# The grouped form's silu(gate) × up product moves from the Pool engine to the Vector engine, one F tile later

A Trainium2 kernel in raw Bass, reviewed for correctness before it was run.

## The reference

~~~python
import numpy as np
import jax
import jax.numpy as jnp
def _softmax(x, axis=-1):
    return jax.nn.softmax(x, axis=axis)
def _gelu(x):
    return jax.nn.gelu(x, approximate=True)
def _silu(x):
    return jax.nn.silu(x)
def _sigmoid(x):
    return jax.nn.sigmoid(x)
def _layernorm(x, axis=-1, eps=1e-05):
    m = jnp.mean(x, axis=axis, keepdims=True)
    v = jnp.var(x, axis=axis, keepdims=True)
    return (x - m) / jnp.sqrt(v + eps)
def _scatter_add(tgt, idx, src, axis=0):
    return tgt.at[idx].add(src)
def _segment_sum(src, seg, n):
    return jax.ops.segment_sum(src, seg, n)
kernel_name = 'mk_adaln_ffn_d1_seqx_r8_1b8680'
def setup_inputs(seed: int=0):
    np.random.seed(seed)
    _w = jnp.asarray
    def _rec_inputs():
        import jax
        import jax.numpy as jnp
        _rk = jax.random.key(seed)
        x = -0.000125 + 0.9999 * jax.random.normal(jax.random.fold_in(_rk, 1), (128, 32, 512), jnp.float32)
        _lenS = 32 - jax.random.randint(jax.random.fold_in(_rk, 7), (128,), 0, max(1, 32 // 4) + 1, jnp.int32)
        _lenS2 = 32 - jax.random.randint(jax.random.fold_in(_rk, 8), (128,), 0, max(1, 32 // 4) + 1, jnp.int32)
        itok_B_0_23 = jax.random.randint(jax.random.fold_in(_rk, 11), (128,), 0, 24, jnp.int32)
        return (x, itok_B_0_23)
    x, itok_B_0_23 = _rec_inputs()
    def _L0_cond_setup():
        import jax, jax.numpy as jnp
        import numpy as np
        R = 16
        ALPHA = 32
        SCALING = ALPHA / R
        SLOTS = 32
        IN_F = 512
        OUT_F = 512
        B, T = (8, 128)
        key = jax.random.key(seed)
        k1, k2, k3, k4, k5, k6 = jax.random.split(key, 6)
        x = jax.random.normal(k1, (B, T, IN_F), dtype=jnp.float32)
        adapter_mapping = jax.random.randint(k2, (B,), 0, SLOTS, dtype=jnp.int32)
        W = jax.random.normal(k3, (OUT_F, IN_F), dtype=jnp.float32) * 0.02
        b = jax.random.normal(k4, (OUT_F,), dtype=jnp.float32) * 0.02
        lora_As = jax.random.normal(k5, (SLOTS, IN_F, R), dtype=jnp.float32) * 0.02
        lora_Bs = jax.random.normal(k6, (SLOTS, R, OUT_F), dtype=jnp.float32) * 0.02
        return {'x': x, 'adapter_mapping': adapter_mapping, 'W': W, 'b': b, 'lora_As': lora_As, 'lora_Bs': lora_Bs}
    _L0_cond_all = _L0_cond_setup()
    _L0_cond_in = {k: v for k, v in _L0_cond_all.items() if k in ('W', 'b', 'lora_As', 'lora_Bs')}
    del _L0_cond_all
    def _L0_ffn_setup():
        import jax, jax.numpy as jnp
        import numpy as np
        HIDDEN = 512
        INTER = 1376
        GROUP = 128
        B, S = (4, 256)
        NIB = jnp.uint32(15)
        def _pack_rows(nib):
            r = nib.reshape(-1, 8, nib.shape[-1])
            shifts = (jnp.arange(8, dtype=jnp.uint32) * 4)[None, :, None]
            return jnp.sum(r << shifts, axis=1, dtype=jnp.uint32)
        def _pack_cols(nib):
            r = nib.reshape(nib.shape[0], -1, 8)
            shifts = (jnp.arange(8, dtype=jnp.uint32) * 4)[None, None, :]
            return jnp.sum(r << shifts, axis=2, dtype=jnp.uint32)
        def _dequant(qw, qz, sc, g_idx):
            shifts = jnp.arange(8, dtype=jnp.uint32) * 4
            wq = qw[:, None, :] >> shifts[None, :, None] & NIB
            wq = wq.reshape(-1, qw.shape[1]).astype(jnp.float32)
            zq = qz[:, :, None] >> shifts[None, None, :] & NIB
            zq = zq.reshape(qz.shape[0], -1).astype(jnp.float32) + 1.0
            return sc[g_idx] * (wq - zq[g_idx])
        key = jax.random.key(seed)
        ks = jax.random.split(key, 7)
        n_groups = HIDDEN // GROUP
        n_groups_d = INTER // GROUP
        x = jax.random.normal(ks[0], (B, S, HIDDEN), jnp.float32)
        nib_w_gu = jax.random.randint(ks[1], (HIDDEN, 2 * INTER), 0, 16).astype(jnp.uint32)
        nib_z_gu = jax.random.randint(ks[2], (n_groups, 2 * INTER), 0, 15).astype(jnp.uint32)
        qweight_gu = _pack_rows(nib_w_gu)
        qzeros_gu = _pack_cols(nib_z_gu)
        scales_gu = jax.random.uniform(ks[3], (n_groups, 2 * INTER), jnp.float32, 0.005, 0.02)
        g_idx_gu = jnp.arange(HIDDEN, dtype=jnp.int32) // GROUP
        nib_w_d = jax.random.randint(ks[4], (INTER, HIDDEN), 0, 16).astype(jnp.uint32)
        nib_z_d = jax.random.randint(ks[5], (n_groups_d, HIDDEN), 0, 15).astype(jnp.uint32)
        qweight_down = _pack_rows(nib_w_d)
        qzeros_down = _pack_cols(nib_z_d)
        scales_down = jax.random.uniform(ks[6], (n_groups_d, HIDDEN), jnp.float32, 0.005, 0.02)
        g_idx_down = jnp.arange(INTER, dtype=jnp.int32) // GROUP
        return {'x': x, 'qweight_gu': qweight_gu, 'qzeros_gu': qzeros_gu, 'scales_gu': scales_gu, 'g_idx_gu': g_idx_gu, 'qweight_down': qweight_down, 'qzeros_down': qzeros_down, 'scales_down': scales_down, 'g_idx_down': g_idx_down}
    _L0_ffn_all = _L0_ffn_setup()
    _L0_ffn_in = {k: v for k, v in _L0_ffn_all.items() if k in ('qweight_gu', 'qzeros_gu', 'scales_gu', 'g_idx_gu', 'qweight_down', 'qzeros_down', 'scales_down', 'g_idx_down')}
    del _L0_ffn_all
    return {'x': x, 'itok_B_0_23': itok_B_0_23, 'L0_cond_W': _L0_cond_in['W'], 'L0_cond_b': _L0_cond_in['b'], 'L0_cond_lora_As': _L0_cond_in['lora_As'], 'L0_cond_lora_Bs': _L0_cond_in['lora_Bs'], 'L0_ffn_qweight_gu': _L0_ffn_in['qweight_gu'], 'L0_ffn_qzeros_gu': _L0_ffn_in['qzeros_gu'], 'L0_ffn_scales_gu': _L0_ffn_in['scales_gu'], 'L0_ffn_g_idx_gu': _L0_ffn_in['g_idx_gu'], 'L0_ffn_qweight_down': _L0_ffn_in['qweight_down'], 'L0_ffn_qzeros_down': _L0_ffn_in['qzeros_down'], 'L0_ffn_scales_down': _L0_ffn_in['scales_down'], 'L0_ffn_g_idx_down': _L0_ffn_in['g_idx_down']}
def reference(x, itok_B_0_23, L0_cond_W, L0_cond_b, L0_cond_lora_As, L0_cond_lora_Bs, L0_ffn_qweight_gu, L0_ffn_qzeros_gu, L0_ffn_scales_gu, L0_ffn_g_idx_gu, L0_ffn_qweight_down, L0_ffn_qzeros_down, L0_ffn_scales_down, L0_ffn_g_idx_down):
    import jax
    import jax.numpy as jnp
    def _L0_cond_ref(x, adapter_mapping, W, b, lora_As, lora_Bs):
        import jax, jax.numpy as jnp
        import numpy as np
        R = 16
        ALPHA = 32
        SCALING = ALPHA / R
        SLOTS = 32
        IN_F = 512
        OUT_F = 512
        B, T = (8, 128)
        base_out = jnp.einsum('bti,oi->bto', x, W) + b
        A = lora_As[adapter_mapping]
        Bm = lora_Bs[adapter_mapping]
        lora_h = jnp.einsum('bti,bir->btr', x, A)
        lora_out = jnp.einsum('btr,bro->bto', lora_h, Bm)
        return base_out + lora_out * SCALING
    def _L0_ffn_ref(x, qweight_gu, qzeros_gu, scales_gu, g_idx_gu, qweight_down, qzeros_down, scales_down, g_idx_down):
        import jax, jax.numpy as jnp
        import numpy as np
        HIDDEN = 512
        INTER = 1376
        GROUP = 128
        B, S = (4, 256)
        NIB = jnp.uint32(15)
        def _pack_rows(nib):
            r = nib.reshape(-1, 8, nib.shape[-1])
            shifts = (jnp.arange(8, dtype=jnp.uint32) * 4)[None, :, None]
            return jnp.sum(r << shifts, axis=1, dtype=jnp.uint32)
        def _pack_cols(nib):
            r = nib.reshape(nib.shape[0], -1, 8)
            shifts = (jnp.arange(8, dtype=jnp.uint32) * 4)[None, None, :]
            return jnp.sum(r << shifts, axis=2, dtype=jnp.uint32)
        def _dequant(qw, qz, sc, g_idx):
            shifts = jnp.arange(8, dtype=jnp.uint32) * 4
            wq = qw[:, None, :] >> shifts[None, :, None] & NIB
            wq = wq.reshape(-1, qw.shape[1]).astype(jnp.float32)
            zq = qz[:, :, None] >> shifts[None, None, :] & NIB
            zq = zq.reshape(qz.shape[0], -1).astype(jnp.float32) + 1.0
            return sc[g_idx] * (wq - zq[g_idx])
        w_gu = _dequant(qweight_gu, qzeros_gu, scales_gu, g_idx_gu)
        inter = jnp.einsum('bsh,hf->bsf', x, w_gu)
        gate, up = (inter[..., :INTER], inter[..., INTER:])
        h = jax.nn.silu(gate) * up
        w_d = _dequant(qweight_down, qzeros_down, scales_down, g_idx_down)
        return jnp.einsum('bsf,fh->bsh', h, w_d)
    x = x + _L0_ffn_ref(_L0_cond_ref(x, itok_B_0_23, L0_cond_W, L0_cond_b, L0_cond_lora_As, L0_cond_lora_Bs), L0_ffn_qweight_gu, L0_ffn_qzeros_gu, L0_ffn_scales_gu, L0_ffn_g_idx_gu, L0_ffn_qweight_down, L0_ffn_qzeros_down, L0_ffn_scales_down, L0_ffn_g_idx_down)
    return x
_drawn_inputs = setup_inputs
def setup_inputs(seed=0):
    import zlib
    import numpy as np
    out = dict(_drawn_inputs(seed))
    spreads = {}
    factors = {}
    for name, (base, spread) in spreads.items():
        noise = np.random.default_rng([zlib.crc32(name.encode()), seed]).standard_normal(out[name].shape)
        drawn = base * np.exp(spread * noise) if base else spread * noise
        out[name] = jnp.asarray(drawn.astype(out[name].dtype))
    for name, factor in factors.items():
        out[name] = (out[name] * factor).astype(out[name].dtype)
    return out
~~~

## The kernel before

This version passed the check below.

Parts that the change does not touch are left out, as marked.

~~~python
from contextlib import ExitStack
import concourse.bass as bass
from concourse import mybir
F32 = mybir.dt.float32
F32R = mybir.dt.float32r
BF16 = mybir.dt.bfloat16
I32 = mybir.dt.int32
U32 = mybir.dt.uint32
ALU = mybir.AluOpType
ACT = mybir.ActivationFunctionType
AX_X = mybir.AxisListType.X
P = 128
D = 512
KT = D // P
F = 1376
FT = -(-F // P)
BATCHES, T = 128, 32
SLOTS, R = 32, 16
TOKENS = BATCHES * T
TN = 512
NT = TOKENS // TN
TILE_BATCHES = TN // T
LB = P // R
LN = LB * T
LG = TN // LN
LORA_SCALE = 2.0
NIBBLES = 8
GU_GROUPS = D // P
D_GROUPS = F // P
BANKS = 4
HI, MID, LO = 0, 32, 64
PARTS = 96
Q_SLOTS = 3
EARLY = 6
SP_B = 4
LATE = 10
D_SLOTS = 2
SCALED = 2
RES_AT = 4
SPLIT_AT = 7
SPLIT_STEPS = 2
GATHER_AT = 4
GATHER_FIRST = 6
GATHER_SPLIT_AT = 6
LORA_AT = 9
def width(m):
    return min(P, F - m * P)
class BankOrder:
# ... lines 49 to 69 left out
    def free(self, part, name, turn=0):
        places, _, uses = self.parts[part]
        bank, _, before = places[name]
        return turn * uses[bank] + before
    def taken(self, part, name, turn=0):
        return self.free(part, name, turn) + 1
def prologue_products():
    zero = [("zero", m, half) for m in range(FT) for half in range(2)]
    return zero[:2 * EARLY] + [("ranks",)] + zero[2 * EARLY:]
def tile_products(grouped, part):
    names = []
    for m in range(FT):
        if part == "first":
            names += [("down zero", m), ("down scale", m)]
        for g in range(GU_GROUPS if grouped else 1):
            names += [("gate", m, g), ("up", m, g)]
            if grouped and g < SCALED and (part != "first" or m >= 2):
                names.append(("down", m, g))
        if m == LORA_AT and part != "last":
            names.append(("ranks",))
    if part == "loop":
# ... lines 91 to 113 left out
def adaln_ffn(nc, xT, slots, wcT, bias, lora_a, lora_b, q_gu, q_gu_tail, qz_gu, s_gu, s_gu_col,
              s_gu_col_tail, gidx_gu, q_d, qz_d, s_d, s_d_col, gidx_d, outT):
    with ExitStack() as ctx:
        def sb(name, shape, dt=F32):
            return ctx.enter_context(nc.sbuf_tensor(name, shape, dt))
        def sem(name):
            return ctx.enter_context(nc.semaphore(name))
# ... lines 121 to 140 left out
        ranks_lo = sb("ranks_lo", [P, TN], F32R)
        acc = sb("acc", [P, 2, 2, TN])
        h_hi = sb("h_hi", [P, 2, TN], F32R)
        h_lo = sb("h_lo", [P, 2, TN], F32R)
# ... lines 145 to 150 left out
        s_d_parts = sb("s_d_parts", [PARTS, D], BF16)
        s_col = sb("s_col", [P, FT, 2, GU_GROUPS])
        s_d_col_sb = sb("s_d_col_sb", [P, SCALED, D_GROUPS])
        bias_sb = sb("bias_sb", [P, KT])
# ... lines 155 to 161 left out
        gidx_float = gidx_sb.bitcast(F32)
        qz_gu_sb = ranks[0:GU_GROUPS, 0:2 * F // NIBBLES].bitcast(U32)
        qz_d_sb = ranks[0:D_GROUPS, TN - 2 * D // NIBBLES:TN - D // NIBBLES].bitcast(U32)
        extremes, due = [ranks[0:1, i:i + 2 * (GU_GROUPS + FT)].rearrange("o (a m) -> o a m", a=2)
                         for i in (2 * F // NIBBLES, TN - 2 * (GU_GROUPS + FT))]
        extremes_due = due.bitcast(I32)
        spare = [acc[:, i // 2, i % 2, :] for i in range(4)]
        z_d_tmp = spare[2].bitcast(U32)[0:D_GROUPS, :]
        scale_in = spare[3][0:PARTS, :]
        scale_rest = spare[2].bitcast(BF16)[0:PARTS, 0:D]
        s_gu_parts = spare[1].bitcast(BF16)[0:PARTS, 0:P]
        z_gu = scratch[0:GU_GROUPS, :].bitcast(BF16)
        unit = [scratch[:, j * TN:(j + 1) * TN] for j in range(SCALED)]
        early_sum = [q_gu_sb[:, j, :].bitcast(F32) for j in range(SCALED)]
        ring = ctx.enter_context(nc.psum_tensor("ring", [P, BANKS, TN], F32))
        down_ps = ctx.enter_context(nc.psum_tensor("down_ps", [P, KT, TN], F32))
        wc_in = [(q_gu_sb, q_d_sb)[k // 2][:, k % 2, :].bitcast(F32) for k in range(KT)]
        q_buffers = [buffer.rearrange("p a n -> p (a n)").bitcast(U32)
                     for buffer in (q_gu_sb, w_new, acc[:, 0], q_d_sb)]
        slots_loaded = sem("slots_loaded")
        gidx_gu_loaded = sem("gidx_gu_loaded")
# ... lines 183 to 226 left out
        y0_made = sem("y0_made")
        silu_made = sem("silu_made")
        h_made = sem("h_made")
        h_hi_made = sem("h_hi_made")
        h_lo_made = sem("h_lo_made")
# ... lines 232 to 234 left out
        filled = sem("filled")
        taken = [sem(f"taken{b}") for b in range(BANKS)]
        SUMS = {True: range(SCALED, KT), False: range(KT)}
        STORES = {True: KT - SCALED + 1, False: KT}
# ... lines 239 to 262 left out
        def split_of(part, m):
            n, step = KT // SPLIT_STEPS, m - SPLIT_AT
            return range(step * n, (step + 1) * n) if part != "last" and 0 <= step < SPLIT_STEPS else ()
        def slot_of(engine, t, b):
            return engine.value_load(slots_sb[0:1, bass.ds(t * TILE_BATCHES + b, 1)],
# ... lines 268 to 275 left out
        def make_member(engine, settle, columns, groups, made):
            idx, wrap = gidx_float[:, columns], member[:, columns]
            settle(engine.tensor_copy(idx, gidx_sb[:, columns]))
            settle(engine.tensor_scalar(wrap, idx, 0.0, float(groups), ALU.is_lt, ALU.mult))
            settle(engine.tensor_tensor(idx, idx, wrap, ALU.add))
            settle(engine.tensor_scalar(idx, idx, 0.0, float(groups - 1), ALU.max, ALU.min))
# ... lines 282 to 291 left out
        def _(sp):
# ... lines 293 to 306 left out
            def wait_taken(order, part, name):
                sp.wait_ge(taken[order.bank(part, name)], order.taken(part, name))
            def load_q_down(grouped, order, m):
                if m == 0 and not grouped:
                    wait_taken(order, "weights", ("zero", FT - 1, 1))
                if m >= D_SLOTS:
# ... lines 313 to 354 left out
            def tiles(grouped):
                order, split_from = orders[grouped], SUMS[grouped][0] * P
                if not grouped:
                    for m in range(FT):
# ... lines 359 to 363 left out
                        for half in range(2):
# ... lines 365 to 369 left out
                            for part in (HI, MID, LO):
                                sp.dma_start(scale_in[part:part + GU_GROUPS, 0:width(m)],
                                             s_gu[:, columns_of(half, m)]).then_inc(s_gu_loaded, 16)
                            wait_taken(order, "weights", ("scale", m, half))
# ... lines 374 to 412 left out
        def _(pool):
            pool.memset(scale_in, 0.0).then_inc(scale_in_cleared, 1)
            pool.iota(column[:, 0:1], [[0, 1]], base=0, channel_multiplier=1)
            pool.iota(column[:, 1:2], [[0, 1]], base=0, channel_multiplier=4)
            pool.iota(extremes_due[:, :, 0:GU_GROUPS], [[0, 2], [1, GU_GROUPS]], base=0,
                      channel_multiplier=0)
            pool.iota(extremes_due[:, :, GU_GROUPS:GU_GROUPS + D_GROUPS], [[0, 2], [1, D_GROUPS]], base=0,
                      channel_multiplier=0)
            pool.iota(extremes_due[:, :, GU_GROUPS + D_GROUPS:], [[0, 2], [1, 1]], base=D_GROUPS - 1,
                      channel_multiplier=0).then_inc(indices_made, 1)
            pool.memset(mask[:], LORA_SCALE).then_inc(mask_made, 1)
            pool.wait_ge(mask_made, 1)
            pool.affine_select(out=mask[:], in_=mask[:], compare_op=ALU.is_ge, fill=0.0, base=0,
                               pattern=[[-R, LB], [0, T]], channel_multiplier=1).then_inc(mask_made, 1)
            pool.wait_ge(mask_made, 2)
            pool.affine_select(out=mask[:], in_=mask[:], compare_op=ALU.is_ge, fill=0.0, base=R - 1,
                               pattern=[[R, LB], [0, T]], channel_multiplier=-1).then_inc(mask_made, 1)
            steps = [0]
            def settle(instruction):
                steps[0] += 1
                instruction.then_inc(pool_step, 1)
                pool.wait_ge(pool_step, steps[0])
            pool.wait_ge(constants_made, 1)
            pool.wait_ge(gidx_d_loaded, 16)
            make_member(pool, settle, slice(D, D + F), D_GROUPS, member_d_made)
            def a_low(t):
                for g in range(LG):
                    pool.wait_ge(adapters_hi_made, (LG + 1) * t + g + 1)
                    pool.tensor_tensor(by_rank(a_lo[:, g]), by_slot(g), by_rank(a_hi[:, g].bitcast(F32)),
                                       ALU.subtract).then_inc(a_lo_made, 1)
            def b_low(t):
                pool.wait_ge(adapters_hi_made, (LG + 1) * (t + 1))
                pool.tensor_tensor(b_lo[:], b_in[:], b_hi[:].bitcast(F32),
                                   ALU.subtract).then_inc(b_lo_made, 1)
            def ranks_low(t):
                pool.wait_ge(ranks_hi_made, t + 1)
                pool.tensor_tensor(ranks_lo[:], ranks[:], ranks_hi[:].bitcast(F32),
                                   ALU.subtract).then_inc(ranks_lo_made, 1)
            a_low(0)
            ranks_low(0)
            def tiles(grouped):
                order, split_from = orders[grouped], SUMS[grouped][0] * P
                def product(t, part, turn, m):
                    a = acc[0:width(m), m % 2]
                    name = ("up", m, GU_GROUPS - 1)
                    pool.wait_ge(silu_made, FT * t + m + 1)
                    pool.wait_ge(taken[order.bank(part, name)], order.taken(part, name, turn))
                    pool.tensor_tensor(a[:, 1], a[:, 0], a[:, 1], ALU.mult).then_inc(h_made, 1)
                def h_low(t, m):
                    n = width(m)
                    pool.wait_ge(h_hi_made, FT * t + m + 1)
                    pool.tensor_tensor(h_lo[0:n, m % 2], acc[0:n, m % 2, 1], h_hi[0:n, m % 2].bitcast(F32),
                                       ALU.subtract).then_inc(h_lo_made, 1)
                def add(t, part, turn, m, j):
                    sum_so_far = early_sum[j] if 2 < m <= RES_AT else res[:, j, :]
                    before = additions(t, part, m - 1) + (m == RES_AT + 1)
                    if not (isinstance(before, int) and before == 0):
                        pool.wait_ge(added[j], before)
                    bank = order.bank(part, ("down", m, j))
                    pool.wait_ge(taken[bank], order.taken(part, ("down", m, j), turn))
                    pool.tensor_tensor(sum_so_far, sum_so_far, unit[j], ALU.add).then_inc(added[j], 1)
                def add_early(t, part, j):
                    pool.wait_ge(added[j], additions(t, part, RES_AT))
                    pool.wait_ge(res_made, t + 1)
                    pool.tensor_tensor(res[:, j, :], res[:, j, :], early_sum[j],
                                       ALU.add).then_inc(added[j], 1)
                def tile(t, part, turn):
                    for m in range(FT):
                        if m >= 1:
                            h_low(t, m - 1)
                        if grouped and m != 2 and (part != "first" or m > 2):
                            for j in range(SCALED):
                                if m == RES_AT + 1:
                                    add_early(t, part, j)
                                add(t, part, turn, m, j)
                        if part == "first":
                            n = width(m)
                            pool.wait_ge(d_hi_made, m + 1)
                            pool.tensor_tensor(d_lo[0:n, m, split_from:], w_new[0:n, m % D_SLOTS, split_from:],
                                               d_hi[0:n, m, split_from:].bitcast(F32),
                                               ALU.subtract).then_inc(d_lo_made, 1)
                        if part != "last" and m == GATHER_SPLIT_AT:
                            a_low(t + 1)
                            b_low(t + 1)
                        if grouped:
                            product(t, part, turn, m)
                        if part != "last" and m == LORA_AT:
                            ranks_low(t + 1)
                    h_low(t, FT - 1)
                    if grouped and part == "last":
                        for m in (FT, FT + 1):
                            for j in range(SCALED):
                                add(t, part, turn, m, j)
                all_tiles(pool, tile)
            in_both_forms(pool, tiles)
        @block.scalar
        def _(act):
            def a_high(t):
                act.wait_ge(a_loaded, 16 * TILE_BATCHES * (t + 1))
                for g in range(LG):
                    act.activation(by_rank(a_hi[:, g]), by_slot(g), ACT.Copy).then_inc(adapters_hi_made, 1)
            def b_high(t):
                act.wait_ge(b_loaded, 16 * TILE_BATCHES * (t + 1))
                act.activation(b_hi[:], b_in[:], ACT.Copy).then_inc(adapters_hi_made, 1)
            def ranks_high(order, part, turn, t):
                bank = order.bank(part, ("ranks",))
                act.wait_ge(taken[bank], order.taken(part, ("ranks",), turn))
                act.activation(ranks_hi[:], ranks[:], ACT.Copy).then_inc(ranks_hi_made, 1)
            def round_y(j, product):
                act.activation(y_hi[:, j, :], product, ACT.Identity,
                               bias=bias_sb[:, j:j + 1]).then_inc(y_hi_made, 1)
            def cond_high(order, part, turn, j):
                act.wait_ge(filled, order.filled(part, ("cond", j), turn))
                round_y(j, ring[:, order.bank(part, ("cond", j)), :])
            for k in range(KT):
                act.wait_ge(x0_loaded[k], 16)
                act.activation(x_hi[:, k, :], x_in[:, k, :], ACT.Copy).then_inc(x_hi_made, 1)
                act.wait_ge(wc_loaded[k], 16)
                act.activation(wc_hi[:, k, :], wc_in[k], ACT.Copy).then_inc(wc_hi_made, 1)
            for n in range(NIBBLES):
                act.wait_ge(zero_unpacked, n + 1)
                act.activation(z_gu[:, n:2 * F:NIBBLES],
                               spare[n % 3].bitcast(U32)[0:GU_GROUPS, 0:2 * F // NIBBLES],
                               ACT.Copy, bias=1.0).then_inc(z_gu_made, 1)
            act.wait_ge(slots_loaded, 16)
            for b in range(TILE_BATCHES - SP_B):
                if b == LB:
                    a_high(0)
# ... lines 541 to 547 left out
            def tiles(grouped):
                order, split_from = orders[grouped], SUMS[grouped][0] * P
                def start_group(t, part, turn, m, half):
                    name = (("gate", "up")[half], m, 0)
                    bank, n = order.bank(part, name), width(m)
                    act.wait_ge(filled, order.filled(part, name, turn))
                    act.activation(acc[0:n, m % 2, half], ring[0:n, bank, :], ACT.Copy,
                                   scale=s_col[0:n, m, half, 0:1]).then_inc(taken[bank], 1)
                def take_unit(t, part, turn, m, j):
                    name, h_tile = ("down", m, j), h_tile_of(part, m)
                    bank, group = order.bank(part, name), min(h_tile, D_GROUPS - 1)
                    free = additions(t, part, -1 if m == 2 else m - 1)
                    if not (isinstance(free, int) and free == 0):
                        act.wait_ge(added[j], free)
                    act.wait_ge(filled, order.filled(part, name, turn))
                    act.activation(early_sum[j] if m == 2 else unit[j], ring[:, bank, :], ACT.Copy,
                                   scale=s_d_col_sb[:, j, group:group + 1]).then_inc(taken[bank], 1)
                def acc_free(t, part, m):
                    if m >= 2:
# ... lines 567 to 569 left out
                def silu(t, part, turn, m):
                    a = acc[0:width(m), m % 2, 0]
                    if grouped:
                        name = ("gate", m, GU_GROUPS - 1)
                        act.wait_ge(taken[order.bank(part, name)], order.taken(part, name, turn))
                        act.activation(a, a, ACT.Silu).then_inc(silu_made, 1)
                    else:
                        name = ("gate", m, 0)
                        bank = order.bank(part, name)
                        act.wait_ge(filled, order.filled(part, name, turn))
                        act.activation(a, ring[0:width(m), bank, :], ACT.Silu).then_inc(taken[bank], 1)
                def h_high(t, part, turn, m):
                    n = width(m)
                    if grouped:
                        act.wait_ge(h_made, FT * t + m + 1)
                    else:
                        name = ("up", m, 0)
                        act.wait_ge(taken[order.bank(part, name)], order.taken(part, name, turn))
                    if m >= 2:
                        act.wait_ge(h_used, (FT - 1) * t + m - 1)
                    elif part != "first":
                        if m == 0:
                            act.wait_ge(h_used, (FT - 1) * t)
                        else:
                            act.wait_ge(down_filled, len(SUMS[grouped]) * t)
                    act.activation(h_hi[0:n, m % 2], acc[0:n, m % 2, 1], ACT.Copy).then_inc(h_hi_made, 1)
                def copy_residual(t, part):
                    act.wait_ge(x_lo_made, KT * (t + 1))
# ... lines 598 to 604 left out
                def tile(t, part, turn):
                    for m in range(FT):
# ... lines 607 to 612 left out
                        if m >= 1:
                            h_high(t, part, turn, m - 1)
                        if grouped and (part != "first" or m >= 2):
                            for j in range(1, SCALED):
                                take_unit(t, part, turn, m, j)
                        if part == "first":
                            n, name = width(m), ("down scale", m)
                            act.wait_ge(taken[order.bank(part, name)], order.taken(part, name))
                            act.activation(d_hi[0:n, m, split_from:], w_new[0:n, m % D_SLOTS, split_from:],
                                           ACT.Copy).then_inc(d_hi_made, 1)
                        if m == RES_AT:
                            copy_residual(t, part)
                        for k in split_of(part, m):
                            act.wait_ge(x_loaded, 16 * (t + 1))
                            act.activation(x_hi[:, k, :], x_in[:, k, :], ACT.Copy).then_inc(x_hi_made, 1)
                        if part != "last" and m == GATHER_SPLIT_AT:
                            a_high(t + 1)
                            b_high(t + 1)
                        silu(t, part, turn, m)
                        if part != "last" and m == LORA_AT:
                            ranks_high(order, part, turn, t + 1)
                    h_high(t, part, turn, FT - 1)
                    if grouped and part == "last":
                        for m in (FT, FT + 1):
                            for j in range(SCALED):
# ... lines 638 to 644 left out
        def _(dve):
# ... lines 646 to 669 left out
            def zero_weights(m):
                order, part = orders[True], "prologue"
                unpack_gate_up(part, m)
                for half in range(2):
                    bank = order.bank(part, ("zero", m, half))
                    dve.wait_ge(filled, order.filled(part, ("zero", m, half)))
                    dve.tensor_tensor(gu_w[:, m, half, :, 0:width(m)], by_half(words(part, m))[:, half],
                                      side_by_side(ring[:, bank, :], m),
                                      ALU.subtract).then_inc(taken[bank], 1)
            def take_ranks(order, part, turn, t):
                bank = order.bank(part, ("ranks",))
# ... lines 681 to 683 left out
                for g in range(LG):
                    r = dve.tensor_tensor(ranks[:, g * LN:(g + 1) * LN], ring[:, bank, g * LN:(g + 1) * LN],
                                          mask[:].rearrange("p b t -> p (b t)"), ALU.mult)
                r.then_inc(taken[bank], 1)
            def y_rest(t, j, product):
                dve.wait_ge(y_hi_made, KT * t + j + 1)
                return dve.scalar_tensor_tensor(y_lo[:, j, :], product, bias_sb[:, j:j + 1],
                                                y_hi[:, j, :].bitcast(F32), ALU.add, ALU.subtract)
            def cond_low(order, part, turn, t, j):
                bank = order.bank(part, ("cond", j))
                y_rest(t, j, ring[:, bank, :]).then_inc(taken[bank], 1)
            dve.wait_ge(indices_made, 1)
            settle(dve.tensor_scalar(column[:, 0:1], column[:, 0:1], 31, None, ALU.bitwise_and))
# ... lines 697 to 700 left out
            dve.wait_ge(gidx_gu_loaded, 16)
            make_member(dve, settle, slice(0, D), GU_GROUPS, member_gu_made)
            for k in range(KT):
                dve.wait_ge(x_hi_made, k + 1)
# ... lines 705 to 709 left out
            for n in range(NIBBLES):
                if n >= 3:
                    dve.wait_ge(z_gu_made, n - 2)
                dve.tensor_scalar(spare[n % 3].bitcast(U32)[0:GU_GROUPS, 0:2 * F // NIBBLES],
                                  qz_gu_sb, 4 * n, 15, ALU.logical_shift_right,
                                  ALU.bitwise_and).then_inc(zero_unpacked, 1)
# ... lines 716 to 754 left out
            def tiles(grouped):
                order, split_from = orders[grouped], SUMS[grouped][0] * P
                steps[0] = before_forms
                if not grouped:
                    for m in range(FT):
                        n = width(m)
                        unpack_gate_up("weights", m)
                        for half in range(2):
# ... lines 763 to 770 left out
                            dve.tensor_tensor(w, by_half(words("weights", m))[:, half],
                                              side_by_side(ring[:, zero, :], m),
                                              ALU.subtract).then_inc(taken[zero], 1)
                            scale = order.bank("weights", ("scale", m, half))
                            dve.wait_ge(taken[zero], order.taken("weights", ("zero", m, half)))
                            dve.wait_ge(filled, order.filled("weights", ("scale", m, half)))
                            dve.tensor_tensor(w, w, side_by_side(ring[:, scale, :], m),
                                              ALU.mult).then_inc(taken[scale], 1)
                def down_weights(m):
                    n = width(m)
                    zero, scale = [order.bank("first", (what, m)) for what in ("down zero", "down scale")]
                    q, w = q_d_sb[0:n, m % D_SLOTS], w_new[0:n, m % D_SLOTS]
                    dve.wait_ge(qd_loaded[m % D_SLOTS], 16 * (m // D_SLOTS + 1))
                    unpack(q)
                    if m >= D_SLOTS:
                        dve.wait_ge(d_lo_made, m - D_SLOTS + 1)
                    elif m == 0 and not grouped:
                        dve.wait_ge(w_moved, 16 * 2 * FT)
                    dve.wait_ge(filled, order.filled("first", ("down zero", m)))
                    if grouped:
                        dve.tensor_tensor(d_hi[0:n, m, 0:split_from], q[:, 0:split_from],
                                          ring[0:n, zero, 0:split_from], ALU.subtract)
                    w, q = w[:, split_from:], q[:, split_from:]
                    dve.tensor_tensor(w, q, ring[0:n, zero, split_from:],
                                      ALU.subtract).then_inc(taken[zero], 1)
                    dve.wait_ge(taken[zero], order.taken("first", ("down zero", m)))
                    dve.wait_ge(filled, order.filled("first", ("down scale", m)))
                    dve.tensor_tensor(w, w, ring[0:n, scale, split_from:],
                                      ALU.mult).then_inc(taken[scale], 1)
                def add_group(part, turn, m, half, g):
                    what, n = ("gate", "up")[half], width(m)
                    bank, last = order.bank(part, (what, m, g)), order.bank(part, (what, m, g - 1))
                    a = acc[0:n, m % 2, half]
                    dve.wait_ge(taken[last], order.taken(part, (what, m, g - 1), turn))
                    dve.wait_ge(filled, order.filled(part, (what, m, g), turn))
                    dve.scalar_tensor_tensor(a, ring[0:n, bank, :], s_col[0:n, m, half, g:g + 1], a,
                                             ALU.mult, ALU.add).then_inc(taken[bank], 1)
                def product(part, turn, m):
                    n = width(m)
                    gate, up = [order.bank(part, (what, m, 0)) for what in ("gate", "up")]
                    dve.wait_ge(taken[gate], order.taken(part, ("gate", m, 0), turn))
                    dve.wait_ge(filled, order.filled(part, ("up", m, 0), turn))
                    dve.tensor_tensor(acc[0:n, m % 2, 1], acc[0:n, m % 2, 0], ring[0:n, up, :],
                                      ALU.mult).then_inc(taken[up], 1)
                def output(t, j):
                    sums = SUMS[grouped]
                    if j == sums[0]:
                        dve.wait_ge(res_made, t + 1)
                    dve.wait_ge(down_filled, len(sums) * t + j - sums[0] + 1)
                    dve.tensor_tensor(res[:, j, :], res[:, j, :], down_ps[:, j, :],
                                      ALU.add).then_inc(out_made, 1)
                def tile(t, part, turn):
                    for m in range(FT):
                        if part == "first":
                            down_weights(m)
                        if grouped:
                            for g in range(1, GU_GROUPS):
                                for half in range(2):
                                    add_group(part, turn, m, half, g)
                                j = (m - 1) * (GU_GROUPS - 1) + g - 1
                                if part != "first" and m >= 1 and j in SUMS[True]:
                                    output(t - 1, j)
                        else:
                            product(part, turn, m)
                            if part != "first" and m == 1:
                                for j in range(KT):
                                    output(t - 1, j)
                        for k in split_of(part, m):
                            dve.wait_ge(x_hi_made, KT * (t + 1) + k + 1)
                            x_low(k)
                        if part != "last" and m == LORA_AT:
                            take_ranks(order, part, turn, t + 1)
                    if part != "last":
                        for j in range(KT):
                            cond_low(order, part, turn, t + 1, j)
                    else:
                        for j in SUMS[grouped]:
                            output(t, j)
                all_tiles(dve, tile)
            in_both_forms(dve, tiles)
        @block.tensor
        def _(pe):
            def wait_free(order, part, name, turn=0):
                bank, before = order.bank(part, name), order.free(part, name, turn)
                if not (isinstance(before, int) and before == 0):
                    pe.wait_ge(taken[bank], before)
                return bank
            def split_product(out, w_hi, w_lo, v_hi, v_lo, start, stop):
                pe.matmul(out, w_hi, v_hi, start=start, stop=False)
                pe.matmul(out, w_hi, v_lo, start=False, stop=False)
                return pe.matmul(out, w_lo, v_hi, start=False, stop=stop)
            def ranks_product(order, part, turn, t):
                bank = wait_free(order, part, ("ranks",), turn)
                pe.wait_ge(x_lo_made, KT * (t + 1))
                for g in range(LG):
                    pe.wait_ge(a_lo_made, LG * t + g + 1)
                    tokens = slice(g * LN, (g + 1) * LN)
                    for k in range(KT):
                        mm = split_product(ring[:, bank, tokens], a_hi[:, g, k], a_lo[:, g, k],
                                           x_hi[:, k, tokens], x_lo[:, k, tokens], k == 0, k == KT - 1)
                mm.then_inc(filled, 1)
            def adapter_product(out, j):
                columns = slice(j * P, (j + 1) * P)
                for g in range(LG):
                    tokens = slice(g * LN, (g + 1) * LN)
                    split_product(out[:, tokens], b_hi[:, g, columns], b_lo[:, g, columns],
                                  ranks_hi[:, tokens], ranks_lo[:, tokens], False, False)
            def cond_product(order, part, turn, t, j):
                bank = wait_free(order, part, ("cond", j), turn)
                columns = slice(j * P, (j + 1) * P)
                if j == 0:
                    pe.wait_ge(ranks_lo_made, t + 1)
                    pe.wait_ge(b_lo_made, t + 1)
                for k in range(KT):
                    mm = split_product(ring[:, bank, :], wc_hi[:, k, columns], wc_lo[:, k, columns],
# ... lines 886 to 889 left out
            def zero_product(order, part, m, half):
                bank = wait_free(order, part, ("zero", m, half))
                for k in range(KT):
                    mm = pe.matmul(ring[:, bank, k * P:k * P + width(m)],
                                   member[0:GU_GROUPS, k * P:(k + 1) * P], z_gu[:, columns_of(half, m)],
                                   start=True, stop=True)
                mm.then_inc(filled, 1)
# ... lines 897 to 928 left out
            def tiles(grouped):
# ... lines 930 to 954 left out
                def group_product(part, turn, m, half, g):
                    name, n = (("gate", "up")[half], m, g), width(m)
                    bank = wait_free(order, part, name, turn)
                    w = gu_w[:, m, half, g, 0:n]
# ... lines 959 to 961 left out
                def general_product(part, turn, m, half):
                    name, n = (("gate", "up")[half], m, 0), width(m)
                    bank = wait_free(order, part, name, turn)
                    for k in range(KT):
# ... lines 966 to 971 left out
                def down_product(t, part, turn, step, js):
# ... lines 973 to 979 left out
                    for j in js:
                        columns = slice(j * P, (j + 1) * P)
                        if j not in sums:
# ... lines 983 to 987 left out
                            continue
                        if m == 0 and part != "first":
                            pe.wait_ge(out_made, len(sums) * (t - 1) + j - sums[0] + 1)
                        mm = split_product(down_ps[:, j, :], d_hi[0:n, m, columns], d_lo[0:n, m, columns],
                                           h_hi[0:n, m % 2], h_lo[0:n, m % 2], m == 0, final)
                        if final:
                            mm.then_inc(down_filled, 1)
                    if not final and js[-1] == KT - 1:
                        mm.then_inc(h_used, 1)
                def tile(t, part, turn):
                    for m in range(FT):
                        if part == "first":
                            down_weight_products(m)
                            if grouped:
                                for half in range(2):
                                    name = ("zero", m, half)
                                    pe.wait_ge(taken[order.bank("prologue", name)],
                                               order.taken("prologue", name))
                        if grouped:
                            for g in range(GU_GROUPS):
                                for half in range(2):
                                    group_product(part, turn, m, half, g)
                                if part != "first" or m >= 2:
                                    down_product(t, part, turn, m, [g])
                        else:
                            for half in range(2):
                                general_product(part, turn, m, half)
                            if part != "first" or m >= 2:
                                down_product(t, part, turn, m, range(KT))
                        if part != "last" and m == LORA_AT:
                            ranks_product(order, part, turn, t + 1)
                    if part != "last":
# ... lines 1020 to 1023 left out
                        if not grouped:
                            for j in range(KT):
                                name = ("cond", j)
                                pe.wait_ge(taken[order.bank(part, name)], order.taken(part, name, turn))
                    else:
                        for m in (FT, FT + 1):
# ... lines 1030 to 1032 left out
def kernel(**inputs):
# ... lines 1034 to 1038 left out
    q_gu = a["L0_ffn_qweight_gu"].reshape(KT, P // NIBBLES, 2, F).transpose(1, 2, 0, 3)
    s_gu = a["L0_ffn_scales_gu"].reshape(GU_GROUPS, 2, F)
    arrays = {
        "xT": a["x"].reshape(TOKENS, D).T,
# ... lines 1043 to 1052 left out
        "s_gu": a["L0_ffn_scales_gu"],
        "s_gu_col": s_gu[..., :full].reshape(GU_GROUPS, 2, FT - 1, P).transpose(3, 2, 1, 0),
        "s_gu_col_tail": s_gu[..., full:].transpose(2, 1, 0),
        "gidx_gu": a["L0_ffn_g_idx_gu"].reshape(1, D),
# ... lines 1057 to 1064 left out
    args = [nc.dram_tensor(name, v.shape, mybir.dt.from_np(v.dtype), kind="ExternalInput").ap()
            for name, v in arrays.items()]
    out = nc.dram_tensor("outT", (D, TOKENS), F32, kind="ExternalOutput").ap()
# ... lines 1068 to 1072 left out
~~~

## The change

In the grouped form, Pool carried the gate-times-up product as well as the low-half subtractions and the scaled down sums. The change gives the product to the Vector engine, which already accumulates the gate and up groups in `acc`. The product of F tile m-1 is issued at the start of step m, so the Silu on the Scalar engine has time to finish. The last product of a tile follows the loop, and `h_made` still tells the Scalar engine when to round h.

~~~diff
--- before.py
+++ after.py
@@ -451,14 +451,8 @@
             a_low(0)
             ranks_low(0)
             def tiles(grouped):
                 order, split_from = orders[grouped], SUMS[grouped][0] * P
-                def product(t, part, turn, m):
-                    a = acc[0:width(m), m % 2]
-                    name = ("up", m, GU_GROUPS - 1)
-                    pool.wait_ge(silu_made, FT * t + m + 1)
-                    pool.wait_ge(taken[order.bank(part, name)], order.taken(part, name, turn))
-                    pool.tensor_tensor(a[:, 1], a[:, 0], a[:, 1], ALU.mult).then_inc(h_made, 1)
                 def h_low(t, m):
                     n = width(m)
                     pool.wait_ge(h_hi_made, FT * t + m + 1)
                     pool.tensor_tensor(h_lo[0:n, m % 2], acc[0:n, m % 2, 1], h_hi[0:n, m % 2].bitcast(F32),
@@ -493,10 +487,8 @@
                                                ALU.subtract).then_inc(d_lo_made, 1)
                         if part != "last" and m == GATHER_SPLIT_AT:
                             a_low(t + 1)
                             b_low(t + 1)
-                        if grouped:
-                            product(t, part, turn, m)
                         if part != "last" and m == LORA_AT:
                             ranks_low(t + 1)
                     h_low(t, FT - 1)
                     if grouped and part == "last":
@@ -811,8 +803,12 @@
                     dve.wait_ge(taken[gate], order.taken(part, ("gate", m, 0), turn))
                     dve.wait_ge(filled, order.filled(part, ("up", m, 0), turn))
                     dve.tensor_tensor(acc[0:n, m % 2, 1], acc[0:n, m % 2, 0], ring[0:n, up, :],
                                       ALU.mult).then_inc(taken[up], 1)
+                def scaled_product(t, m):
+                    a = acc[0:width(m), m % 2]
+                    dve.wait_ge(silu_made, FT * t + m + 1)
+                    dve.tensor_tensor(a[:, 1], a[:, 0], a[:, 1], ALU.mult).then_inc(h_made, 1)
                 def output(t, j):
                     sums = SUMS[grouped]
                     if j == sums[0]:
                         dve.wait_ge(res_made, t + 1)
@@ -820,8 +816,10 @@
                     dve.tensor_tensor(res[:, j, :], res[:, j, :], down_ps[:, j, :],
                                       ALU.add).then_inc(out_made, 1)
                 def tile(t, part, turn):
                     for m in range(FT):
+                        if grouped and m >= 1:
+                            scaled_product(t, m - 1)
                         if part == "first":
                             down_weights(m)
                         if grouped:
                             for g in range(1, GU_GROUPS):
@@ -839,8 +837,10 @@
                             dve.wait_ge(x_hi_made, KT * (t + 1) + k + 1)
                             x_low(k)
                         if part != "last" and m == LORA_AT:
                             take_ranks(order, part, turn, t + 1)
+                    if grouped:
+                        scaled_product(t, FT - 1)
                     if part != "last":
                         for j in range(KT):
                             cond_low(order, part, turn, t + 1, j)
                     else:
~~~

## The check

The check is the build for the chip, then a run in the instruction-level simulator with its race detector on. The run must end, and the outputs must be finite and agree with the reference within bounds. The ways it can end:

A. it passes
B. a data race: two accesses to the same memory (SBUF, PSUM or DRAM) that nothing orders, a PSUM bank conflict among them
C. a semaphore race: a wait that different increments can meet, or an increment or clear that is not ordered with a wait and can change what the wait sees
D. deadlock or hang: instructions wait on each other for ever, whether the build finds the cycle, the simulator stops, or the run times out
E. NaN or inf turns up in an output or on the way
F. wrong values: finite, but they differ from the reference by more than the check allows
G. a read of memory that was never written or still holds another tile's data, or an access out of bounds
H. the build refuses the kernel: no space, an operand or instruction that the hardware rules do not allow, or a check of the builder such as low-precision accumulation
I. the chip stops the program with an error

## The review, before the run

**Counts.** FT is 11. `scaled_product(t, m - 1)` runs for m = 1..10 and once more after the loop with FT - 1. That makes 11 increments of `h_made` per tile, all from the Vector engine and in order. `h_high` waits for `FT * t + m + 1`, which matches. The wait on `silu_made` uses the same formula against one increment per Silu. Only the grouped form is touched. Safe.

**Deadlock.** At the start of step m the Vector engine waits for silu(m-1). The Scalar engine issues that at the end of its step m-1, after waiting for `("gate", m-1, 3)`, which the Vector engine has already issued.
- `h_high(m-1)` falls in Scalar step m and needs the product from the start of Vector step m.
- From m = 2 on, the down product at step m uses h of tile m-2, which is ready a step earlier.
- At m = 9, `take_ranks` precedes product 9, while `ranks_high` follows silu(9).
- At the tile end, `scaled_product(t, FT - 1)` precedes `cond_low`. The Scalar engine's `h_high(FT - 1)` can therefore proceed.

No cycle found.

**Pool after the removal.** `h_low` reads `acc[.., 1]`, which another engine now writes. Its wait on `h_hi_made` covers this: the Scalar engine waited for `h_made` before that increment. The `a_lo`, `b_lo` and `ranks_lo` rewrites are ordered through `ranks_hi_made` and `h_hi_made`, not through the dropped waits. Safe.

**Reuse of `acc`.** The next writer of the slot is `start_group` at m+2, or `start_group` in the next token tile for the last two F tiles. The Scalar engine has by then waited for `h_made` of tile m in `h_high`. The gate half's reader is thus finished. Safe.

**Gate operand.** `a[:, 0]` is written by the Scalar engine's in-place Silu, and `dve.wait_ge(silu_made, FT * t + m + 1)` orders it. Safe.

**Up operand.** This place deserves the least trust. `a[:, 1]` is last written by `add_group(part, turn, m, 1, 3)` on the Vector engine, which increments `taken[bank]` for `("up", m, 3)`. The old Pool code waited for exactly that increment, with `name = ("up", m, GU_GROUPS - 1)`. The new function has no such wait.

`silu_made` does not stand in for it. `silu` waits for `("gate", m, GU_GROUPS - 1)`, and the up add is issued after the gate add. For t = 0, m = 0 the Vector order is gate 3, up 3, then (next step) the wait for `silu_made` ≥ 1 and the product. The Silu may finish while up 3 is still writing. None of the Scalar engine's visible waits before that Silu names up 3 either.

What remains is program order on one engine. The Trainium skill's page "VectorE: DVE Perf Modes" says that the drain between operations does not make a same-engine read after write safe, and that stale reads were measured.

This kernel follows that rule elsewhere. `add_group` waits for `taken[last]` even when the Vector engine made the previous add. `down_weights` waits for its own `taken[zero]` before rereading `w`. `settle` does the same after each step, and Pool waits for its own `mask_made` and `added[j]`. The new product breaks the pattern: a read after write, and also a write after write, on `acc[0:n, m % 2, 1]`.

At most steps nothing stands between the two instructions. At a few there is an `x_low`, `take_ranks` or `output`, but no visible wait there names up 3's increment. A simulator that executes in order would probably compute the right numbers, so the race detector is what should report this.

**Other.** The new product touches no PSUM, so it adds no bank conflict. Shapes are `[width(m), TN]` in float32, with both inputs starting at partition 0. The arithmetic is unchanged, and all bytes read have been written.

Chances: A 0.11, B 0.82, C 0.01, D 0.03, E 0.005, F 0.01, G 0.005, H 0.005, I 0.005.

Forecast: B.

## The result

The version failed with a data race.

~~~text
RaceCondition: Single-core race (core 0)
READ(acc) without proper synchronization with prior op WRITE(acc) which is DVE instruction #98, but this READ is only synchronized with DVE instructions through #97.
Prior Instruction I-4114 : DVE TensorScalarPtr wait:S[filled]>=33 out=[dt.float32@acc_set+512:[[2048, 128], [1, 512]]] in=[dt.float32@ring_set:[[2048, 128], [1, 512]], dt.float32@s_col_set+7:[[88, 128], [1, 1]], dt.float32@acc_set+512:[[2048, 128], [1, 512]]] op0=AluOpType.mult reverse0=False op1=AluOpType.add reverse1=False apply_transpose=False is_tensor_scalar_addr=False is_scalar_tensor_tensor=True is_tensor_tensor_scan=False negate_second_output=False  update:S[taken0]++1
Current Instruction I-4116 : DVE TensorTensor wait:S[silu_made]>=1 out=[dt.float32@acc_set+512:[[2048, 128], [1, 512]]] in=[dt.float32@acc_set:[[2048, 128], [1, 512]], dt.float32@acc_set+512:[[2048, 128], [1, 512]]] op=AluOpType.mult  update:S[h_made]++1
~~~

## The repair

A later version passed the same check. Against the failing version:

~~~diff
--- before.py
+++ after.py
@@ -798,33 +798,35 @@
                     dve.scalar_tensor_tensor(a, ring[0:n, bank, :], s_col[0:n, m, half, g:g + 1], a,
                                              ALU.mult, ALU.add).then_inc(taken[bank], 1)
                 def product(part, turn, m):
                     n = width(m)
                     gate, up = [order.bank(part, (what, m, 0)) for what in ("gate", "up")]
                     dve.wait_ge(taken[gate], order.taken(part, ("gate", m, 0), turn))
                     dve.wait_ge(filled, order.filled(part, ("up", m, 0), turn))
                     dve.tensor_tensor(acc[0:n, m % 2, 1], acc[0:n, m % 2, 0], ring[0:n, up, :],
                                       ALU.mult).then_inc(taken[up], 1)
-                def scaled_product(t, m):
+                def scaled_product(t, part, turn, m):
                     a = acc[0:width(m), m % 2]
+                    name = ("up", m, GU_GROUPS - 1)
                     dve.wait_ge(silu_made, FT * t + m + 1)
+                    dve.wait_ge(taken[order.bank(part, name)], order.taken(part, name, turn))
                     dve.tensor_tensor(a[:, 1], a[:, 0], a[:, 1], ALU.mult).then_inc(h_made, 1)
                 def output(t, j):
                     sums = SUMS[grouped]
                     if j == sums[0]:
                         dve.wait_ge(res_made, t + 1)
                     dve.wait_ge(down_filled, len(sums) * t + j - sums[0] + 1)
                     dve.tensor_tensor(res[:, j, :], res[:, j, :], down_ps[:, j, :],
                                       ALU.add).then_inc(out_made, 1)
                 def tile(t, part, turn):
                     for m in range(FT):
                         if grouped and m >= 1:
-                            scaled_product(t, m - 1)
+                            scaled_product(t, part, turn, m - 1)
                         if part == "first":
                             down_weights(m)
                         if grouped:
                             for g in range(1, GU_GROUPS):
                                 for half in range(2):
                                     add_group(part, turn, m, half, g)
                                 j = (m - 1) * (GU_GROUPS - 1) + g - 1
                                 if part != "first" and m >= 1 and j in SUMS[True]:
                                     output(t - 1, j)
@@ -833,19 +835,19 @@
                             if part != "first" and m == 1:
                                 for j in range(KT):
                                     output(t - 1, j)
                         for k in split_of(part, m):
                             dve.wait_ge(x_hi_made, KT * (t + 1) + k + 1)
                             x_low(k)
                         if part != "last" and m == LORA_AT:
                             take_ranks(order, part, turn, t + 1)
                     if grouped:
-                        scaled_product(t, FT - 1)
+                        scaled_product(t, part, turn, FT - 1)
                     if part != "last":
                         for j in range(KT):
                             cond_low(order, part, turn, t + 1, j)
                     else:
                         for j in SUMS[grouped]:
                             output(t, j)
                 all_tiles(dve, tile)
             in_both_forms(dve, tiles)
         @block.tensor
~~~

## Why

The product now runs on the Vector engine after the add that finishes one of its inputs, in the reported trip straight after it, and nothing there orders the two by completion. The new function waits once, `dve.wait_ge(silu_made, FT * t + m + 1)`, then reads and overwrites `a[:, 1]`. That half of `acc` was last written by `add_group` for the up half with g = 3. The Pool code that was removed waited for exactly that add, through `name = ("up", m, GU_GROUPS - 1)` and `taken[order.bank(part, name)]`. The move kept the Silu wait and dropped this one.

The message identifies both instructions.
- **Prior instruction.** `s_col` has shape `[P, FT, 2, GU_GROUPS]`, so the column of (m, half, g) is 8m + 4·half + g. `s_col_set+7` is therefore m = 0, half = 1, g = 3, the last up add.
- **Its target.** A row of `acc` is 2048 elements, and (m % 2, half) starts at 1024·(m % 2) + 512·half. `acc_set+512` is the up half of slot 0.
- **Current instruction.** It waits for `silu_made` ≥ 1. With FT·t + m + 1 = 1 this is t = 0, m = 0. It reads `acc_set` and `acc_set+512` and writes `acc_set+512`.

In Vector order these are gate 3, up 3, then the product at the start of step m = 1, before `down_weights(1)`. Of the Vector engine's own adds to `acc`, the latest that the visible waits chain into the product through another engine is gate 3. Its increment of `taken` releases the Silu, because `silu` names `("gate", m, GU_GROUPS - 1)`, and the Silu raises `silu_made`. Up 3 is issued after gate 3 and lies outside that chain.

This agrees with the report that the read is synchronised only through #97 while the writer is #98. Taking #97 to be gate 3 is an inference from the loop order; the message does not print it.

The decisive lines of the repair are `name = ("up", m, GU_GROUPS - 1)` and `dve.wait_ge(taken[order.bank(part, name)], order.taken(part, name, turn))`. Up 3 makes the awaited increment on completion; in this trip it is `S[taken0]++1`. The product can then start only after up 3 has written its output. The same wait orders the product's own write to `a[:, 1]` after that write.

This is a cure, since it waits for the writer itself, and it restores the order that Pool had. It cannot block for ever on this account, because up 3 is earlier in the same engine's stream.

The new parameters `part` and `turn` and the two changed calls only carry what `order.bank` and `order.taken` need. The kept `silu_made` wait orders the gate half `a[:, 0]` and has no part in the fault. No other line changes.

The detector stopped at the first product. The code shows the same missing wait for every later m and t of the grouped form. Whether an intervening `take_ranks` or `output` orders some of those trips indirectly is not settled, because the bank order and parts of `take_ranks` are left out. What values the failing version would have produced was not run.

## On a chip

It could do harm on a chip: the Trainium skill's page "VectorE: DVE Perf Modes" reports measured stale reads between two consecutive Vector instructions with no semaphore between them, and says that the drain does not prevent them. Here the wait for the Silu adds some delay after gate 3, so whether the last columns of up 3 would really be read stale depends on timing that nothing shown measures.

## The review in hindsight

The review forecast B and named the pair that the detector reported, down to t = 0, m = 0. The deciding step was to ask of each input of the moved product who wrote it last and which wait names that writer. For the gate half it found `silu_made`. For the up half it compared the removed Pool wait with the new function and wrote "The new function has no such wait."

It then closed the tempting way out, that the Silu implies the up add, with the line in `silu` that waits for `("gate", m, GU_GROUPS - 1)` and the gate-then-up order in the loop. It also refused program order as an answer, pointing to the `taken[last]` wait in `add_group` and the `taken[zero]` wait in `down_weights`, where the Vector engine waits for its own earlier result. The message bears out the pair and the missing order between them, and no flaw shows in this part of the review.

## What to carry to other kernels

When an operation moves to the engine that produces one of its inputs, keep the wait on that producer's increment: the run above shows the race detector rejecting a Vector read that follows a Vector write in program order only. For each operand of the moved operation, name the last writer, and check that a wait or an explicit drain covers it. A wait on a third engine does not cover work of the producer which that engine had not waited for, directly or through others; here the Silu covered the gate add but not the up add issued after it.
